# Delta-rule attention block with layer norms and a quantized gated feed-forward

A Trainium2 kernel in raw Bass, and a series of changes to it. Each change is traced through the code, then its result is given.

The kernel runs as four blocks of per-engine programs: setup folds and transposes the weights, a second block computes norms, keys and Gram matrices per sequence, a third inverts 32 by 32 lower blocks, and the last does attention and feed-forward. The first three blocks each close with `end_program()`, which clears the semaphores in `held` and runs an all-engine barrier. In the last block `overlapped` runs pass `i` with the attention of sequence `i` beside the feed-forward of sequence `i - 1`, so passes 0 and `NS` do only one half. SP loads and stores, PE multiplies into the eight banks of `ps`, ACT and DVE empty those banks, and Pool makes the normalised tiles. Counting semaphores order the engines inside a block: in a loop each pass raises a count by a fixed amount, and waiters compare it with a multiple of the pass number or of its neighbour.

## The inputs

The reference program's inputs, by name, type and shape:

~~~text
L0_attn_x: float32 [32, 512, 256]
L0_attn_dn_g: float32 [256]
L0_attn_dn_b: float32 [256]
L0_attn_gates_w: float32 [256, 768]
L0_attn_gates_b: float32 [768]
L0_attn_lr_w: float32 [256, 1]
L0_attn_lr_b: float32 [1]
L0_attn_out_w: float32 [256, 256]
L0_attn_out_b: float32 [256]
L0_attn_mn_g: float32 [256]
L0_attn_mn_b: float32 [256]
L0_attn_w1: float32 [256, 256]
L0_attn_b1: float32 [256]
L0_attn_w2: float32 [256, 256]
L0_attn_b2: float32 [256]
L0_ffn_w_gate: int32 [768, 256]
L0_ffn_w_up: int32 [768, 256]
L0_ffn_w_down: int32 [256, 768]
~~~

## The kernel

This version passes the check below. Parts that the changes do not touch are left out, as marked.

~~~python
from contextlib import ExitStack
import concourse.bass as bass
from concourse import mybir
ALU = mybir.AluOpType
ACT = mybir.ActivationFunctionType
F32 = mybir.dt.float32
F32R = mybir.dt.float32r
I32 = mybir.dt.int32
P = 128
EPS = 1e-5
QUANT = 1.0 / 127.0
SUB = 32
A0, A1, A2, S0, FG, FU, FO0, FO1 = range(8)
def wait(eng, sem, value):
    if isinstance(value, int) and value <= 0:
        return
    eng.wait_ge(sem, value)
def delta_block_kernel(nc, x, dn_g, dn_b, gates_w, gates_b, lr_w, lr_b, out_w, out_b, mn_g, mn_b,
                       w1, b1, w2, b2, w_gate, w_up, w_down, out):
    NS, T, C = x.shape
    H = w_gate.shape[0]
    TB, CB, HB = T // P, C // P, H // P
    LR, V0, WALL = 2 * C, 2 * C + 2, 3 * C + 2
    OFF = TB * P
    GCOL = {(1, 0): OFF, (3, 0): OFF + P, (3, 1): OFF + 2 * P, (3, 2): OFF + 3 * P,
            (2, 0): OFF + 4 * P, (2, 1): OFF + 5 * P}
    GW = OFF + 6 * P
    KXE = TB * C
    E_LR, E_S, E_B, E_R1, E_SH = (KXE + TB * q for q in range(5))
    KXW = KXE + 5 * TB
    NSUB = T // SUB
    GROUP = P // NSUB
    SLOTS = NS // GROUP
    QPB = P // SUB
    assert TB == 4 and CB == 2 and NS % GROUP == 0 and NS >= 3
    kx_d = nc.dram_tensor("kx_scratch", [NS, P, KXW], F32, kind="Internal").ap()
    gg_d = nc.dram_tensor("gg_scratch", [NS, P, GW], F32, kind="Internal").ap()
    low_d = nc.dram_tensor("low_scratch", [NS * NSUB, SUB * SUB], F32, kind="Internal").ap()
    inv_d = nc.dram_tensor("inv_scratch", [NS * NSUB, SUB * SUB], F32, kind="Internal").ap()
# ... lines 40 to 45 left out
    with ExitStack() as ctx:
        def sb(name, shape, dt=F32, c=ctx):
            return c.enter_context(nc.sbuf_tensor(name, shape, dt))
        held = []
        def sem(name):
            held.append(nc.alloc_semaphore(name=name))
            return held[-1]
        def sems(name, n):
            return [sem(f"{name}{k}") for k in range(n)]
        def end_program():
            nc.clear_and_free_semaphores(held)
            held.clear()
            nc.all_engine_barrier()
        ps = ctx.enter_context(nc.psum_tensor("ps", [P, 8, 512], F32))
# ... lines 60 to 84 left out
        ready = ctx.enter_context(nc.semaphore("ready"))
        with ExitStack() as sx:
# ... lines 87 to 104 left out
            wvT = sb("wvT", [P, CB, C], c=sx)
            minus = sem("minus")
            pads, loaded, ints_in = sem("pads"), sem("loaded"), sem("ints_in")
            ones_set, zeroed, diff_done, diff_bc_done = sem("ones_set"), sem("zeroed"), sem("diff_done"), sem("diff_bc_done")
# ... lines 109 to 111 left out
            with nc.Block() as block:
                @block.sync
                def _(sp):
                    sp.wait_ge(pads, 2)
                    gv = gates_w.rearrange("(k p) o -> p k o", p=P)
                    col = lambda v: v.rearrange("(k p) -> p k", p=P)
                    row = lambda v: v.rearrange("(a c) -> a c", a=1)
                    for dst, src in (
                        (wall[:, :, 0:2 * C], gv[:, :, 0:2 * C]),
                        (wall[:, :, V0:WALL], gv[:, :, 2 * C:3 * C]),
                        (wall[:, :, LR:LR + 1], lr_w.rearrange("(k p) o -> p k o", p=P)),
                        (brow[:, 0:2 * C], row(gates_b)[:, 0:2 * C]),
                        (brow[:, V0:WALL], row(gates_b)[:, 2 * C:3 * C]),
                        (brow[:, LR:LR + 1], row(lr_b)),
                        (dcol[:, 0, :], col(dn_g)), (dcol[:, 1, :], col(dn_b)),
                        (mcol[:, 0, :], col(mn_g)), (mcol[:, 1, :], col(mn_b)), (mcol[:, 2, :], col(b1)),
                        (wo[:, :, :], out_w.rearrange("(k p) o -> p k o", p=P)),
                        (w1raw[:, :, :], w1.rearrange("(k p) o -> p k o", p=P)),
                        (w2f[:, :, :], w2.rearrange("(k p) o -> p k o", p=P)),
                        (borow[:, :], row(out_b).partition_broadcast(P)),
                        (b2_bc[:, :], row(b2).partition_broadcast(P)),
                    ):
                        with nc.allow_non_contiguous_dma(reason="a few columns, once"):
                            sp.dma_start(dst, src).then_inc(loaded, 16)
                    sp.dma_start(wgi[:, :, :], w_gate.rearrange("(h p) c -> p h c", p=P)).then_inc(ints_in, 16)
                    sp.dma_start(wui[:, :, :], w_up.rearrange("(h p) c -> p h c", p=P)).then_inc(ints_in, 16)
                    sp.dma_start(wdi[:, :, :], w_down.rearrange("(k p) h -> p k h", p=P)).then_inc(ints_in, 16)
                    sp.wait_ge(loaded, 16 * 16)
                    sp.wait_ge(ints_in, 48)
                @block.gpsimd
                def _(pool):
                    pool.memset(wall[:, :, LR:V0], 0.0).then_inc(pads, 1)
                    pool.memset(brow[:, LR:V0], 0.0).then_inc(pads, 1)
                    pool.memset(ones[:, :], 1.0).then_inc(ones_set, 1)
                    pool.wait_ge(ones_set, 1)
                    pool.affine_select(out=ident[:, :], in_=ones[:, :], compare_op=ALU.is_equal, fill=0.0,
                                       base=0, pattern=[[-1, P]], channel_multiplier=1).then_inc(id_done, 1)
                    pool.memset(mask32[:, :], 0.0).then_inc(zeroed, 1)
                    pool.memset(mask64[:, :], 0.0).then_inc(zeroed, 1)
                    pool.wait_ge(zeroed, 2)
                    pool.memset(mask32[SUB:2 * SUB, 0:SUB], -1.0)
                    pool.memset(mask32[3 * SUB:4 * SUB, 2 * SUB:3 * SUB], -1.0).then_inc(minus, 1)
                    pool.wait_ge(minus, 1)
                    pool.memset(mask64[2 * SUB:4 * SUB, 0:2 * SUB], -1.0).then_inc(minus, 1)
                    pool.wait_ge(minus, 2)
                    pool.memset(eps4[:, :], EPS)
                    pool.memset(mhalf4[:, :], -0.5)
                    pool.memset(zero4[:, :], 0.0)
                    pool.memset(one4[:, :], 1.0)
                    pool.memset(x32[:, :, :], 0.0).then_inc(x32_zero, 1)
                    pool.wait_ge(x32_zero, 1)
                @block.vector
                def _(dve):
                    dve.wait_ge(ones_set, 1)
                    dve.wait_ge(loaded, 16 * 16)
                    dve.tensor_tensor(diff[:, :], dcol[:, 1, :], dcol[:, 0, :], ALU.subtract).then_inc(diff_done, 1)
                    dve.wait_ge(diff_done, 1)
                    for k in range(CB):
                        dve.tensor_scalar(diff_bc[:, k, :], ones[:, :], diff[:, k:k + 1], None,
                                          ALU.mult).then_inc(diff_bc_done, 1)
                    dve.tensor_scalar(bo_bc[:, :], borow[:, :], 1.0 / C, None, ALU.mult).then_inc(misc, 1)
                    for k in range(CB):
                        dve.tensor_scalar(w1f[:, k, :], w1raw[:, k, :], mcol[:, 0, k:k + 1], None,
                                          ALU.mult).then_inc(misc, 1)
                    dve.wait_ge(shift_done, 2)
                    for k in range(CB):
                        dve.scalar_tensor_tensor(out=wfold[:, k, :], in0=wall[:, k, :], scalar=dcol[:, 0, k:k + 1],
                                                 in1=shift[:, :], op0=ALU.mult, op1=ALU.add).then_inc(fold_done, 1)
                    dve.wait_ge(fold_done, CB)
                    dve.tensor_copy(wk[:, :, :], wfold[:, :, C:C + C + 2]).then_inc(misc, 1)
                    dve.wait_ge(b1_ps, 1)
                    dve.tensor_tensor(b1f[:, :], ps[:, 3, 0:CB], mcol[:, 2, :], ALU.add).then_inc(misc, 1)
                    dve.wait_ge(tq_ps, 1)
                    dve.tensor_copy(wqT[:, :, :].rearrange("p a b -> p (a b)"), ps[:, 4, :]).then_inc(tq_done, 1)
                    dve.wait_ge(tq_ps, 2)
                    dve.tensor_copy(wvT[:, :, :].rearrange("p a b -> p (a b)"), ps[:, 5, :]).then_inc(tq_done, 1)
                    dve.wait_ge(vo_ps, 1)
                    dve.tensor_copy(wvo[:, :, :].rearrange("p a b -> p (a b)"), ps[:, 6, :]).then_inc(vo_done, 1)
                    dve.wait_ge(ints_in, 48)
                    dve.tensor_copy(wgf[:, :, :], wgi[:, :, :]).then_inc(ints_f, 1)
                    dve.tensor_copy(wuf[:, :, :], wui[:, :, :]).then_inc(ints_f, 1)
                    dve.tensor_copy(wdf[:, :, :], wdi[:, :, :]).then_inc(ints_f, 1)
                    dve.wait_ge(misc, 5)
                @block.scalar
                def _(act):
                    act.wait_ge(shift_ps, 1)
                    act.activation(shift[:, 0:512], ps[:, 0, :], ACT.Copy, scale=1.0 / C).then_inc(shift_done, 1)
                    act.activation(shift[:, 512:WALL], ps[:, 1, 0:WALL - 512], ACT.Copy, scale=1.0 / C).then_inc(shift_done, 1)
                    g = 0
                    for dst in (wgT, wuT):
                        for k in range(CB):
                            for n in range(0, HB, 2):
                                act.wait_ge(wt_ps, g + 1)
                                act.activation(dst[:, k, n * P:(n + 2) * P], ps[:, g % 2, 0:2 * P], ACT.Copy).then_inc(wt_ev, 1)
                                g += 1
                    for n in range(HB):
                        act.wait_ge(wt_ps, g + 1)
                        act.activation(wdT[:, n, :], ps[:, g % 2, 0:C], ACT.Copy).then_inc(wt_ev, 1)
                        g += 1
                @block.tensor
                def _(pe):
                    pe.wait_ge(loaded, 16 * 16)
                    pe.wait_ge(ones_set, 1)
                    pe.wait_ge(diff_bc_done, CB)
                    for bank, lo, hi in ((0, 0, 512), (1, 512, WALL)):
                        for k in range(CB):
                            pe.matmul(ps[:, bank, 0:hi - lo], diff_bc[:, k, :], wall[:, k, lo:hi], start=(k == 0), stop=False)
                        mm = pe.matmul(ps[:, bank, 0:hi - lo], ones[0:1, :], brow[:, lo:hi], start=False, stop=True)
                    mm.then_inc(shift_ps, 1)
                    for m in range(CB):
                        for k in range(CB):
                            mm = pe.matmul(ps[:, 3, m:m + 1], w1raw[:, k, m * P:(m + 1) * P], mcol[:, 1, k:k + 1],
                                           start=(k == 0), stop=(k == CB - 1))
                    mm.then_inc(b1_ps, 1)
                    pe.wait_ge(id_done, 1)
                    pe.wait_ge(fold_done, CB)
                    for bank, c0 in ((4, 0), (5, V0)):
                        for m in range(CB):
                            for k in range(CB):
                                mm = pe.transpose(ps[:, bank, m * C + k * P:m * C + (k + 1) * P],
                                                  wfold[:, k, c0 + m * P:c0 + (m + 1) * P], ident[:, :])
                        mm.then_inc(tq_ps, 1)
                    pe.wait_ge(tq_done, 2)
                    for m in range(CB):
                        for k in range(CB):
                            mm = pe.matmul(ps[:, 6, m * C:(m + 1) * C], wvT[:, k, m * P:(m + 1) * P], wo[:, k, :],
                                           start=(k == 0), stop=(k == CB - 1))
                    mm.then_inc(vo_ps, 1)
                    pe.wait_ge(ints_f, 3)
                    pe.wait_ge(shift_done, 2)
                    g = 0
                    for src in (wgf, wuf):
                        for k in range(CB):
                            for n in range(0, HB, 2):
                                wait(pe, wt_ev, g - 1)
                                for q in range(2):
                                    mm = pe.transpose(ps[:, g % 2, q * P:(q + 1) * P], src[:, n + q, k * P:(k + 1) * P], ident[:, :])
                                mm.then_inc(wt_ps, 1)
                                g += 1
                    for n in range(HB):
                        pe.wait_ge(wt_ev, g - 1)
                        for k in range(CB):
                            mm = pe.transpose(ps[:, g % 2, k * P:(k + 1) * P], wdf[:, k, n * P:(n + 1) * P], ident[:, :])
                        mm.then_inc(wt_ps, 1)
                        g += 1
                    pe.wait_ge(wt_ev, g)
                    pe.wait_ge(vo_done, 1)
                    pe.wait_ge(x32_zero, 1)
                    pe.nop().then_inc(ready, 1)
            end_program()
        with ExitStack() as kc:
            bst = sb("bst", [P, TB, 6], c=kc)
            mv = sb("mv", [P, TB, 2], c=kc)
            lns = sb("lns", [P, 8, TB], c=kc)
            exln = sb("exln", [P, 4, TB], c=kc)
            sqj = sb("sqj", [P, TB, C], c=kc)
            ssq = sb("ssq", [P, TB], c=kc)
            rn = sb("rn", [P, TB], c=kc)
            knT = sb("knT", [P, CB, T], c=kc)
            x_in, kx_out, gg_out, low_out = sem("x_in"), sem("kx_out"), sem("gg_out"), sem("low_out")
            bn_done, mv_done, ln_done, xh_done = sems("bn_done", TB), sem("mv_done"), sem("ln_done"), sem("xh_done")
            lstep = sems("lstep", 8)
            xhT_ps, xhT_ev = sems("xhT_ps", CB), sems("xhT_ev", CB)
            k_ps, sq_done, rn_done = sems("k_ps", TB), sem("sq_done"), sem("rn_done")
            ex_done, lr_done, kn_done = sem("ex_done"), sem("lr_done"), sem("kn_done")
# ... lines 277 to 288 left out
            with nc.Block() as block:
                def sp_stores(sp, n):
# ... lines 291 to 295 left out
                    for a in range(QPB):
                        sp.dma_start(low_v[n][a], gg[a * SUB:(a + 1) * SUB, 0:OFF].rearrange("p (j c) -> p j c", c=P)
                                     [:, :, a * SUB:(a + 1) * SUB]).then_inc(low_out, 16)
                @block.sync
                def _(sp):
                    sp.dma_start(xt[:, :, :], x_v[0]).then_inc(x_in, 16)
                    sp.wait_ge(xh_done, 1)
                    sp.dma_start(xt[:, :, :], x_v[1]).then_inc(x_in, 16)
                    with sp.Fori(0, NS - 2) as i:
                        sp.wait_ge(xh_done, i + 2)
                        sp.dma_start(xt[:, :, :], x_v[i + 2]).then_inc(x_in, 16)
                        sp_stores(sp, i)
                    sp_stores(sp, NS - 2)
                    sp_stores(sp, NS - 1)
                    sp.wait_ge(kx_out, 16 * NS)
                    sp.wait_ge(gg_out, 16 * NS)
                    sp.wait_ge(low_out, 16 * QPB * NS)
                def stats(dve, n):
                    dve.wait_ge(x_in, 16 * (n + 1))
                    wait(dve, ln_done, n)
                    for j in range(TB):
                        dve.bn_stats(bst[:, j, :], xt[:, j, :]).then_inc(bn_done[j], 1)
                    for j in range(TB):
                        dve.wait_ge(bn_done[j], n + 1)
                        dve.wait_ge(ready, 1)
                        agg = dve.bn_aggr(mv[:, j, :], bst[:, j, :])
                    agg.then_inc(mv_done, 1)
                def dve_g(dve, n):
                    dve.wait_ge(g_ps[1], n + 1)
                    wait(dve, gg_out, 16 * n)
                    dve.tensor_copy(gg[:, gparts[1][1]:gparts[1][2]], ps[:, G1, :]).then_inc(g_ev[1], 1)
                def dve_body(dve, i, prev, more):
                    dve.wait_ge(xhT_ps[1], i + 1)
                    wait(dve, k_ps[TB - 1], i)
                    dve.tensor_copy(xhT[:, 1, :], ps[:, T1, :]).then_inc(xhT_ev[1], 1)
                    dve.wait_ge(ln_done, i + 1)
                    wait(dve, kx_out, 16 * i)
                    dve.tensor_copy(kx[:, E_S:KXW], exln[:, :, :].rearrange("p q j -> p (q j)")).then_inc(ex_done, 1)
                    if prev:
                        dve.wait_ge(knT_ps[1], i)
# ... lines 336 to 343 left out
                    wait(dve, knT_ps[1], i)
                    dve.tensor_tensor(kx3, ps[:, K0:K0 + TB, 0:C], rn[:, :].unsqueeze(2).broadcast_to([P, TB, C]),
                                      ALU.mult).then_inc(kn_done, 1)
                    if prev:
                        dve_g(dve, i - 1)
                @block.vector
                def _(dve):
                    stats(dve, 0)
                    piped(dve_body, lambda e: (
                        e.wait_ge(knT_ps[1], NS),
                        e.tensor_copy(knT[:, 1, :], ps[:, G1, :]).then_inc(knT_ev[1], 1),
                        dve_g(e, NS - 1)))(dve)
# ... lines 356 to 378 left out
                def _(act):
                    piped(act_body, lambda e: (
                        e.wait_ge(knT_ps[0], NS),
                        e.activation(knT[:, 0, :], ps[:, G0, :], ACT.Copy).then_inc(knT_ev[0], 1),
                        act_g(e, NS - 1)))(act)
                def norms(pool, n):
                    m, v = mv[:, :, 0], mv[:, :, 1]
                    L = [lns[:, q, :] for q in range(8)]
                    s_, b_, r1, sh = (exln[:, q, :] for q in range(4))
                    steps = [(L[0], v, eps4[:, :], ALU.add), (r1, L[0], mhalf4[:, :], ALU.pow),
                             (L[1], r1, r1, ALU.mult), (L[2], L[1], v, ALU.mult), (L[3], L[2], eps4[:, :], ALU.add),
                             (L[4], L[3], mhalf4[:, :], ALU.pow), (s_, L[4], r1, ALU.mult),
                             (L[5], s_, m, ALU.mult)]
                    pool.wait_ge(mv_done, n + 1)
                    wait(pool, ex_done, n)
                    wait(pool, xh_done, n)
                    for q, (o, a, b, op) in enumerate(steps):
                        pool.tensor_tensor(o, a, b, op).then_inc(lstep[q], 1)
                        pool.wait_ge(lstep[q], n + 1)
                    pool.tensor_tensor(b_, one4[:, :], L[5], ALU.subtract)
                    pool.tensor_tensor(L[6], m, r1, ALU.mult).then_inc(ln_half, 1)
                    pool.wait_ge(ln_half, n + 1)
                    pool.tensor_tensor(sh, zero4[:, :], L[6], ALU.subtract).then_inc(ln_done, 1)
                def make_xh(pool, n):
                    pool.wait_ge(ln_done, n + 1)
                    for k in range(CB):
                        wait(pool, xhT_ps[k], n)
                    pool.wait_ge(ready, 1)
                    for j in range(TB):
                        op = pool.tensor_scalar(xh[:, j, :], xt[:, j, :], exln[:, 0, j:j + 1], exln[:, 1, j:j + 1],
                                                ALU.mult, ALU.add)
                    op.then_inc(xh_done, 1)
                ln_half = sem("ln_half")
                def pool_body(pool, i, prev, more):
                    if more:
                        norms(pool, i + 1)
                    pool.wait_ge(sq_done, i + 1)
                    wait(pool, kn_done, i)
                    pool.tensor_tensor(rn[:, :], ssq[:, :], mhalf4[:, :], ALU.pow).then_inc(rn_done, 1)
                    if more:
                        make_xh(pool, i + 1)
                @block.gpsimd
                def _(pool):
                    norms(pool, 0)
                    make_xh(pool, 0)
                    piped(pool_body, lambda e: None)(pool)
# ... lines 425 to 466 left out
                def _(pe):
                    piped(pe_body, lambda e: (
                        pe_knT(e, NS - 1), pe_gram(e, NS - 1)))(pe)
            end_program()
        with ExitStack() as ic:
# ... lines 472 to 478 left out
            with nc.Block() as block:
                @block.sync
                def _(sp):
                    sp.dma_start(low[:, :, :], low_lane).then_inc(low_in, 16)
                    sp.wait_ge(subd, SUB - 1)
                    sp.dma_start(inv_lane, inv[:, :, :]).then_inc(inv_out, 16)
                    sp.wait_ge(inv_out, 16)
                @block.vector
                def _(dve):
                    dve.memset(inv[:, :, :], 0.0).then_inc(inv_zero, 1)
                    dve.wait_ge(inv_zero, 1)
                    dve.memset(inv[:, :, 0:SUB * SUB:SUB + 1], 1.0).then_inc(inv_one, 1)
                    dve.wait_ge(inv_one, 1)
                    dve.wait_ge(low_in, 16)
                    for j in range(SUB - 1):
                        n, w = SUB - 1 - j, j + 1
                        t4 = tmp[:, :, 0:n * w].rearrange("p s (r c) -> p s r c", c=w)
                        if j:
                            dve.wait_ge(subd, j)
                        dve.tensor_tensor(t4, low4[:, :, j + 1:SUB, j:j + 1].broadcast_to([P, SLOTS, n, w]),
                                          inv4[:, :, j:j + 1, 0:w].broadcast_to([P, SLOTS, n, w]),
                                          ALU.mult).then_inc(prod, 1)
                        dve.wait_ge(prod, j + 1)
                        dve.tensor_tensor(inv4[:, :, j + 1:SUB, 0:w], inv4[:, :, j + 1:SUB, 0:w], t4,
                                          ALU.subtract).then_inc(subd, 1)
            end_program()
        with ExitStack() as mc:
            def mb(name, shape, dt=F32):
                return sb(name, shape, dt, c=mc)
# ... lines 508 to 555 left out
            def diag(j):
                return gg[:, j * P:(j + 1) * P]
            def blk(j):
                return slice(j * P, (j + 1) * P)
            def overlapped(body):
                def run(eng):
                    body(eng, 0, True, False)
                    with eng.Fori(1, NS) as i:
                        body(eng, i, True, True)
                    body(eng, NS, False, True)
                return run
            with nc.Block() as block:
                def pe_transposes(pe, banks, src, done):
                    for k in range(CB):
                        for j in range(TB):
                            mm = pe.transpose(ps[:, banks[k], blk(j)], src[:, j, blk(k)], ident[:, :])
                        mm.then_inc(done[k], 1)
                def pe_zstep(pe, i, j):
                    pe.wait_ge(w_ev[j], i + 1)
# ... lines 575 to 585 left out
                def pe_bt(pe, i, j):
# ... lines 587 to 590 left out
                    if j == 0:
                        mm.then_inc(bt_ps, 1)
                def pe_square(pe, bank, lhs, rhs, done):
                    for m in range(CB):
                        for k in range(CB):
                            mm = pe.matmul(ps[:, bank, m * C:(m + 1) * C], lhs[:, k, blk(m)], rhs[:, k, :],
                                           start=(k == 0), stop=(k == CB - 1))
                    mm.then_inc(done, 1)
                def pe_tokens(pe, bank, half, lhs, rhs, done):
                    for q in range(2):
                        for k in range(CB):
                            mm = pe.matmul(ps[:, bank, q * C:(q + 1) * C], lhs[:, k, blk(2 * half + q)], rhs[:, k, :],
                                           start=(k == 0), stop=(k == CB - 1))
                    mm.then_inc(done, 1)
                def pe_ffn(pe, i, h):
                    if h == 0:
# ... lines 607 to 611 left out
                    for w, bank, done in ((wgT, FG, gate_ps[h]), (wuT, FU, up_ps[h])):
                        if bank == FU and h:
                            pe.wait_ge(hf_ev[h - 1], i)
                        for k in range(CB):
                            for part in (x3h, x3l):
                                mm = pe.matmul(ps[:, bank, :], w[:, k, blk(h)], part[:, k, :],
                                               start=(k == 0 and part is x3h), stop=(k == CB - 1 and part is x3l))
                        mm.then_inc(done, 1)
                def pe_down(pe, i, half):
                    if half == 0:
# ... lines 622 to 630 left out
                    mm.then_inc(fo_ps[half], 1)
                def pe_body(pe, i, att, ffn):
                    if ffn:
                        pe.wait_ge(xh2_done, i)
# ... lines 635 to 739 left out
                def _(pe):
                    overlapped(pe_body)(pe)
                def act_ffn(act, i, h):
                    act.wait_ge(gate_ps[h], i)
                    wait(act, hf_ev[h - 2 if h >= 2 else HB - 2 + h], i if h >= 2 else i - 1)
                    act.activation(sg[:, h % 2, :], ps[:, FG, :], ACT.Silu, scale=QUANT).then_inc(sg_ev[h], 1)
                def act_hh(act, i, h):
                    act.wait_ge(hf_ev[h], i)
                    wait(act, fo_ps[1], i - 1)
                    act.activation(hh[:, h, :], hf[:, h % 2, :], ACT.Copy).then_inc(hh_ev[h], 1)
                def act_z(act, i, j):
                    act.wait_ge(z_ps[j], i + 1)
                    wait(act, bt_ps, i)
                    act.activation(z[:, j, :], ps[:, A1, 0:C], ACT.Copy).then_inc(z_ev[j], 1)
                def act_body(act, i, att, ffn):
                    if ffn:
                        act.wait_ge(t2_ps[0], i)
                        act.activation(xh2T[:, 0, :], ps[:, FO0, :], ACT.Copy).then_inc(t2_ev[0], 1)
                    if att:
                        act.wait_ge(xT_ps, i + 1)
                        act.activation(xT32[:, :, :].rearrange("p j c -> p (j c)"), ps[:, A2, :], ACT.Copy).then_inc(xT_ev, 1)
                    if ffn:
                        for m in range(CB):
# ... lines 763 to 765 left out
                            act.activation(h1[:, m, :], ps[:, FG + m, :], ACT.Relu, bias=b1f[:, m:m + 1]).then_inc(h1_ev[m], 1)
                    if att:
                        act.wait_ge(ht_ps[0], i + 1)
                        wait(act, y_ps[1], i)
# ... lines 770 to 772 left out
                    if ffn:
                        for k in range(CB):
                            act.wait_ge(t3_ps[k], i)
                            act.activation(x3h[:, k, :], ps[:, FO0 + k, :], ACT.Copy).then_inc(x3h_ev[k], 1)
                    if att:
                        act_z(act, i, 1)
                    if ffn:
                        act_ffn(act, i, 0)
                        act_hh(act, i, 0)
                        act_ffn(act, i, 1)
                    if att:
                        act_z(act, i, 0)
                    if ffn:
                        act_hh(act, i, 1)
                        act_ffn(act, i, 2)
                        act_hh(act, i, 2)
                    if att:
                        act.wait_ge(bt_ps, i + 1)
                        act.activation(bt[:, :, :].rearrange("p k c -> p (k c)"), ps[:, A2, :], ACT.Copy).then_inc(bt_ev, 1)
                    if ffn:
                        act_ffn(act, i, 3)
                        act_hh(act, i, 3)
                    if att:
                        act.wait_ge(e_ps, i + 1)
                        act.activation(e_[:, :, :].rearrange("p k c -> p (k c)"), ps[:, A0, :], ACT.Copy).then_inc(e_ev, 1)
# ... lines 798 to 803 left out
                def _(act):
                    overlapped(act_body)(act)
                def masked(dve, mask, src_ps, done, i):
                    dve.wait_ge(src_ps, i + 1)
                    if mask is mask64:
                        dve.wait_ge(xT64_ps, i + 1)
                    else:
                        wait(dve, x128_ps, i)
                    dve.tensor_tensor(p1[:, :, :], ps[:, A0, :].rearrange("p (j c) -> p j c", c=P),
                                      mask[:, :].unsqueeze(1).broadcast_to([P, TB, P]), ALU.mult).then_inc(done, 1)
                def plus(dve, dst, bank, src, src_ps, done, i):
                    dve.wait_ge(src_ps, i + 1)
                    dve.tensor_tensor(dst[:, :, :], ps[:, bank, :].rearrange("p (j c) -> p j c", c=P), src[:, :, :],
                                      ALU.add).then_inc(done, 1)
                def dve_w(dve, i, j):
                    dve.wait_ge(w_ps[j], i + 1)
                    dve.scalar_tensor_tensor(out=wt[:, j, :], in0=kx3[:, j, :], scalar=kx[:, E_LR + j:E_LR + j + 1],
                                             in1=ps[:, A0, 0:C], op0=ALU.mult, op1=ALU.subtract).then_inc(w_ev[j], 1)
                def dve_stats(dve, n_done, bst_, mv_, bns, mvd):
                    for j in range(TB):
                        dve.wait_ge(bns[j], n_done)
                        dve.wait_ge(ready, 1)
                        agg = dve.bn_aggr(mv_[:, j, :], bst_[:, j, :])
                    agg.then_inc(mvd, 1)
                def dve_x2(dve, i, half):
                    dve.wait_ge(mo_ps[half], i)
                    if half == 0:
                        dve.wait_ge(xa_done, i)
                        wait(dve, ot_ev[1], i - 1)
                        wait(dve, ln3_done, i - 1)
                    for j in (2 * half, 2 * half + 1):
                        dve.scalar_tensor_tensor(out=x2[:, j, :], in0=xa2[:, j, :], scalar=shf[:, j:j + 1],
                                                 in1=ps[:, FO0 + half, (j % 2) * C:(j % 2 + 1) * C],
                                                 op0=ALU.add, op1=ALU.add).then_inc(x2_ev[j], 1)
                    for j in (2 * half, 2 * half + 1):
                        dve.wait_ge(x2_ev[j], i)
                        dve.bn_stats(bs3[:, j, :], x2[:, j, :]).then_inc(bn3[j], 1)
                def dve_up(dve, i, h):
# ... lines 842 to 846 left out
                    dve.tensor_tensor(hf[:, h % 2, :], ps[:, FU, :], sg[:, h % 2, :], ALU.mult).then_inc(hf_ev[h], 1)
                def dve_body(dve, i, att, ffn):
                    if ffn:
                        dve.wait_ge(t2_ps[1], i)
                        dve.tensor_copy(xh2T[:, 1, :], ps[:, FO1, :]).then_inc(t2_ev[1], 1)
                    if att:
                        masked(dve, mask32, p32_ps, p32_ev, i)
                        dve.wait_ge(kx_in, (i + 1) * 16)
                        wait(dve, z_ps[3], i)
                        dve.tensor_scalar(wt[:, 3, :], kx3[:, 3, :], kx[:, E_LR + 3:E_LR + 4], None,
# ... lines 857 to 859 left out
                    if ffn:
                        dve_x2(dve, i, 0)
                    if att:
                        masked(dve, mask64, p64_ps, p64_ev, i)
                    if ffn:
                        dve_x2(dve, i, 1)
                        dve_stats(dve, i, bs3, mv3, bn3, mv3_done)
                    if att:
                        plus(dve, x128, A1, x64, x128_ps, x128_ev, i)
                        dve.wait_ge(ht_ps[1], i + 1)
# ... lines 870 to 873 left out
                    if ffn:
# ... lines 875 to 878 left out
                        dve_up(dve, i, 0)
                    if att:
                        dve_w(dve, i, 0)
                    if ffn:
                        for h in range(1, 5):
                            dve_up(dve, i, h)
                    if att:
                        dve.wait_ge(m2_ps, i + 1)
                        dve.tensor_tensor(m2[:, :, :], ps[:, A1, :].rearrange("p (k c) -> p k c", c=C),
                                          bo_bc[:, :].unsqueeze(1).broadcast_to([P, CB, C]), ALU.add).then_inc(m2_ev, 1)
                    if ffn:
                        dve_up(dve, i, 5)
                    if att:
                        dve.wait_ge(xin, (i + 1) * 16)
                        wait(dve, xh2_done, i)
                        wait(dve, xa_done, i)
                        wait(dve, ln2_done, i)
                        for j in range(TB):
                            if j % 2 == 0:
                                dve.wait_ge(y_ps[j // 2], i + 1)
                            dve.scalar_tensor_tensor(out=a0[:, j, :], in0=xt[:, j, :], scalar=kx[:, E_R1 + j:E_R1 + j + 1],
                                                     in1=ps[:, (A0, A2)[j // 2], (j % 2) * C:(j % 2 + 1) * C],
                                                     op0=ALU.mult, op1=ALU.add).then_inc(a0_ev[j], 1)
                        for j in range(TB):
                            dve.wait_ge(a0_ev[j], i + 1)
                            dve.bn_stats(bs2[:, j, :], a0[:, j, :]).then_inc(bn2[j], 1)
                        dve_stats(dve, i + 1, bs2, mv2, bn2, mv2_done)
                    if ffn:
                        wait(dve, out_st, 16 * (i - 1))
                        for half in range(2):
                            dve.wait_ge(fo_ps[half], i)
                            dve.scalar_tensor_tensor(
                                out=ot[:, 2 * half:2 * half + 2, :].rearrange("p j c -> p (j c)"), in0=ps[:, FO0 + half, :],
                                scalar=QUANT * QUANT, in1=x2[:, 2 * half:2 * half + 2, :].rearrange("p j c -> p (j c)"),
                                op0=ALU.mult, op1=ALU.add).then_inc(ot_ev[half], 1)
                @block.vector
                def _(dve):
                    overlapped(dve_body)(dve)
                def pool_norm(pool, n_done, mv_, ls, sc, steps, mvd, done):
                    pool.wait_ge(mvd, n_done)
                    pool.tensor_tensor(ls[:, 0, :], mv_[:, :, 1], eps4[:, :], ALU.add).then_inc(steps[0], 1)
                    pool.wait_ge(steps[0], n_done)
                    pool.tensor_tensor(sc[:, 0, :], ls[:, 0, :], mhalf4[:, :], ALU.pow).then_inc(steps[1], 1)
                    pool.wait_ge(steps[1], n_done)
                    pool.tensor_tensor(ls[:, 1, :], sc[:, 0, :], mv_[:, :, 0], ALU.mult).then_inc(steps[2], 1)
                    pool.wait_ge(steps[2], n_done)
                    pool.tensor_tensor(sc[:, 1, :], zero4[:, :], ls[:, 1, :], ALU.subtract).then_inc(done, 1)
                def pool_scale(pool, n_done, dst, src, scale, shift, made):
                    pool.wait_ge(made, n_done)
                    pool.wait_ge(ready, 1)
                    for j in range(TB):
                        op = pool.tensor_scalar(dst[:, j, :], src[:, j, :], scale[:, j:j + 1], shift[:, j:j + 1],
                                                ALU.mult, ALU.add)
                    return op
                def pool_body(pool, i, att, ffn):
                    if att:
                        pool.wait_ge(xin, (i + 1) * 16)
                        pool.wait_ge(kx_in, (i + 1) * 16)
                        for k in range(CB):
                            wait(pool, ht_ps[k], i)
                        wait(pool, bt_ps, i)
                        pool.wait_ge(ready, 1)
                        for j in range(TB):
                            op = pool.tensor_scalar(xh[:, j, :], xt[:, j, :], kx[:, E_S + j:E_S + j + 1],
                                                    kx[:, E_B + j:E_B + j + 1], ALU.mult, ALU.add)
                        op.then_inc(xhm_done, 1)
                    if ffn:
                        pool_norm(pool, i, mv3, ls3, sc3, l3, mv3_done, ln3_done)
                        for k in range(CB):
                            wait(pool, t3_ps[k], i - 1)
                        pool_scale(pool, i, xh3, x2, sc3[:, 0, :], sc3[:, 1, :], ln3_done).then_inc(xh3_done, 1)
                    if att:
                        wait(pool, xa_done, i)
                        pool.tensor_tensor(xa[:, :, :], xt[:, :, :], b2_bc[:, :].unsqueeze(1).broadcast_to([P, TB, C]),
                                           ALU.add).then_inc(xb_done, 1)
                    if ffn:
                        for h in range(HB):
                            pool.wait_ge(hh_ev[h], i)
                            wait(pool, fo_ps[1], i - 1)
                            pool.tensor_tensor(hl[:, h, :], hf[:, h % 2, :], hh[:, h, :].bitcast(F32),
                                               ALU.subtract).then_inc(hl_ev[h], 1)
                    if att:
                        pool_norm(pool, i + 1, mv2, ls2, sc2, l2, mv2_done, ln2_done)
                        for k in range(CB):
                            wait(pool, t2_ps[k], i)
                        pool_scale(pool, i + 1, xh2, a0, sc2[:, 0, :], sc2[:, 1, :], ln2_done).then_inc(xh2_done, 1)
                        for j in range(TB):
                            wait(pool, x2_ev[j], i)
                        pool.wait_ge(xb_done, i + 1)
                        pool.tensor_tensor(shf[:, :], kx[:, E_SH:E_SH + TB], zero4[:, :], ALU.add).then_inc(sh_done, 1)
                        pool.tensor_tensor(xa2[:, :, :], xa[:, :, :], a0[:, :, :], ALU.add).then_inc(xa_done, 1)
                @block.gpsimd
                def _(pool):
                    overlapped(pool_body)(pool)
                def load_inv(sp, n):
                    for a in range(QPB):
                        sp.dma_start(x32[a * SUB:(a + 1) * SUB, :, a * SUB:(a + 1) * SUB], inv_v[n][a]).then_inc(inv_in, 16)
                def load_next(sp, n):
                    sp.wait_ge(x64_ev, n)
                    load_inv(sp, n)
# ... lines 979 to 983 left out
                    sp.wait_ge(w_ev[0], n)
                    sp.dma_start(kx[:, :], kx_d[n]).then_inc(kx_in, 16)
                    sp.wait_ge(xb_done, n)
                    sp.dma_start(xt[:, :, :], x_v[n]).then_inc(xin, 16)
                def store_out(sp, n):
                    sp.wait_ge(ot_ev[0], n + 1)
                    sp.wait_ge(ot_ev[1], n + 1)
                    sp.dma_start(out_v[n], ot[:, :, :]).then_inc(out_st, 16)
                @block.sync
                def _(sp):
                    load_inv(sp, 0)
                    sp.dma_start(gg[:, :], gg_d[0]).then_inc(gg_in, 16)
                    sp.dma_start(kx[:, :], kx_d[0]).then_inc(kx_in, 16)
                    sp.dma_start(xt[:, :, :], x_v[0]).then_inc(xin, 16)
                    load_next(sp, 1)
                    with sp.Fori(1, NS - 1) as i:
                        load_next(sp, i + 1)
                        store_out(sp, i - 1)
                    store_out(sp, NS - 2)
                    store_out(sp, NS - 1)
                    sp.wait_ge(out_st, 16 * NS)
_INS = ['L0_attn_x', 'L0_attn_dn_g', 'L0_attn_dn_b', 'L0_attn_gates_w', 'L0_attn_gates_b', 'L0_attn_lr_w',
        'L0_attn_lr_b', 'L0_attn_out_w', 'L0_attn_out_b', 'L0_attn_mn_g', 'L0_attn_mn_b', 'L0_attn_w1', 'L0_attn_b1',
        'L0_attn_w2', 'L0_attn_b2', 'L0_ffn_w_gate', 'L0_ffn_w_up', 'L0_ffn_w_down']
def kernel(**inputs):
# ... lines 1009 to 1014 left out
    for name in _INS:
        a = _np.ascontiguousarray(inputs[name])
        arrays[f"in_{name}_dram"] = a
        args.append(nc.dram_tensor(f"in_{name}_dram", a.shape, _mybir.dt.from_np(a.dtype), kind="ExternalInput").ap())
    shape = arrays["in_L0_attn_x_dram"].shape
    args.append(nc.dram_tensor("out_0_dram", shape, _mybir.dt.float32, kind="ExternalOutput").ap())
# ... lines 1021 to 1024 left out
~~~

## The check

Each version is built for the chip and then run in the instruction-level simulator with its race detector on. The run must end, and the outputs must be finite and agree with the reference within bounds. A version can fail by a data race (a PSUM bank conflict among them), a semaphore race, a deadlock, NaN or inf, wrong values, a read of memory that it has not written, or a refusal by the build. The simulator fills memory that was never written with NaN and refuses most reads of bytes that still belong to an earlier tile.

## Change 1, to the kernel above

~~~diff
--- before.py
+++ after.py
@@ -316,8 +316,8 @@
                     for j in range(TB):
                         dve.bn_stats(bst[:, j, :], xt[:, j, :]).then_inc(bn_done[j], 1)
                     for j in range(TB):
+                        dve.wait_ge(ready, 1)
                         dve.wait_ge(bn_done[j], n + 1)
-                        dve.wait_ge(ready, 1)
                         agg = dve.bn_aggr(mv[:, j, :], bst[:, j, :])
                     agg.then_inc(mv_done, 1)
                 def dve_g(dve, n):
@@ -400,10 +400,10 @@
                     pool.wait_ge(ln_half, n + 1)
                     pool.tensor_tensor(sh, zero4[:, :], L[6], ALU.subtract).then_inc(ln_done, 1)
                 def make_xh(pool, n):
-                    pool.wait_ge(ln_done, n + 1)
+                    pool.wait_ge(ready, 1)
                     for k in range(CB):
                         wait(pool, xhT_ps[k], n)
-                    pool.wait_ge(ready, 1)
+                    pool.wait_ge(ln_done, n + 1)
                     for j in range(TB):
                         op = pool.tensor_scalar(xh[:, j, :], xt[:, j, :], exln[:, 0, j:j + 1], exln[:, 1, j:j + 1],
                                                 ALU.mult, ALU.add)
@@ -821,8 +821,8 @@
                                              in1=ps[:, A0, 0:C], op0=ALU.mult, op1=ALU.subtract).then_inc(w_ev[j], 1)
                 def dve_stats(dve, n_done, bst_, mv_, bns, mvd):
                     for j in range(TB):
+                        dve.wait_ge(ready, 1)
                         dve.wait_ge(bns[j], n_done)
-                        dve.wait_ge(ready, 1)
                         agg = dve.bn_aggr(mv_[:, j, :], bst_[:, j, :])
                     agg.then_inc(mvd, 1)
                 def dve_x2(dve, i, half):
@@ -914,7 +914,9 @@
                 @block.vector
                 def _(dve):
                     overlapped(dve_body)(dve)
-                def pool_norm(pool, n_done, mv_, ls, sc, steps, mvd, done):
+                def pool_norm(pool, n_done, read, n_read, mv_, ls, sc, steps, mvd, done):
+                    for k in range(CB):
+                        wait(pool, read[k], n_read)
                     pool.wait_ge(mvd, n_done)
                     pool.tensor_tensor(ls[:, 0, :], mv_[:, :, 1], eps4[:, :], ALU.add).then_inc(steps[0], 1)
                     pool.wait_ge(steps[0], n_done)
@@ -924,8 +926,8 @@
                     pool.wait_ge(steps[2], n_done)
                     pool.tensor_tensor(sc[:, 1, :], zero4[:, :], ls[:, 1, :], ALU.subtract).then_inc(done, 1)
                 def pool_scale(pool, n_done, dst, src, scale, shift, made):
+                    pool.wait_ge(ready, 1)
                     pool.wait_ge(made, n_done)
-                    pool.wait_ge(ready, 1)
                     for j in range(TB):
                         op = pool.tensor_scalar(dst[:, j, :], src[:, j, :], scale[:, j:j + 1], shift[:, j:j + 1],
                                                 ALU.mult, ALU.add)
@@ -933,24 +935,21 @@
                 def pool_body(pool, i, att, ffn):
                     if att:
                         pool.wait_ge(xin, (i + 1) * 16)
-                        pool.wait_ge(kx_in, (i + 1) * 16)
+                        wait(pool, xa_done, i)
+                        pool.tensor_tensor(xa[:, :, :], xt[:, :, :], b2_bc[:, :].unsqueeze(1).broadcast_to([P, TB, C]),
+                                           ALU.add).then_inc(xb_done, 1)
+                        pool.wait_ge(ready, 1)
                         for k in range(CB):
                             wait(pool, ht_ps[k], i)
                         wait(pool, bt_ps, i)
-                        pool.wait_ge(ready, 1)
+                        pool.wait_ge(kx_in, (i + 1) * 16)
                         for j in range(TB):
                             op = pool.tensor_scalar(xh[:, j, :], xt[:, j, :], kx[:, E_S + j:E_S + j + 1],
                                                     kx[:, E_B + j:E_B + j + 1], ALU.mult, ALU.add)
                         op.then_inc(xhm_done, 1)
                     if ffn:
-                        pool_norm(pool, i, mv3, ls3, sc3, l3, mv3_done, ln3_done)
-                        for k in range(CB):
-                            wait(pool, t3_ps[k], i - 1)
+                        pool_norm(pool, i, t3_ps, i - 1, mv3, ls3, sc3, l3, mv3_done, ln3_done)
                         pool_scale(pool, i, xh3, x2, sc3[:, 0, :], sc3[:, 1, :], ln3_done).then_inc(xh3_done, 1)
-                    if att:
-                        wait(pool, xa_done, i)
-                        pool.tensor_tensor(xa[:, :, :], xt[:, :, :], b2_bc[:, :].unsqueeze(1).broadcast_to([P, TB, C]),
-                                           ALU.add).then_inc(xb_done, 1)
                     if ffn:
                         for h in range(HB):
                             pool.wait_ge(hh_ev[h], i)
@@ -958,9 +957,7 @@
                             pool.tensor_tensor(hl[:, h, :], hf[:, h % 2, :], hh[:, h, :].bitcast(F32),
                                                ALU.subtract).then_inc(hl_ev[h], 1)
                     if att:
-                        pool_norm(pool, i + 1, mv2, ls2, sc2, l2, mv2_done, ln2_done)
-                        for k in range(CB):
-                            wait(pool, t2_ps[k], i)
+                        pool_norm(pool, i + 1, t2_ps, i, mv2, ls2, sc2, l2, mv2_done, ln2_done)
                         pool_scale(pool, i + 1, xh2, a0, sc2[:, 0, :], sc2[:, 1, :], ln2_done).then_inc(xh2_done, 1)
                         for j in range(TB):
                             wait(pool, x2_ev[j], i)
~~~

The change reorders waits before `bn_aggr`, `make_xh` and `pool_scale`, moves the `t3_ps` and `t2_ps` waits into `pool_norm`, and moves the `xa` add ahead of the `xh` loop. Two things are to be checked: whether `xt` stays intact until its last reader although `xb_done` now rises before `xh` is made, and whether every wait moved earlier in the Pool stream can be met there.

`xt` has three readers per pass. The `xh` loop and the DVE's `a0` loop read `kx` in the same instructions (`E_S`, `E_B`, `E_R1`). In `load_next` the `kx` load is issued before `sp.wait_ge(xb_done, n)` and the `xt` load after it. The kernel above therefore holds `kx` for those readers without SP's wait on `xb_done`, and the unchanged waits that do so precede the `xt` load too; no other count that Pool raises has moved ahead of the `xh` loop. The third reader, the `xa` add, raises `xb_done` itself. `xt` stays intact.

`wait(pool, xa_done, i)` asks for Pool's own last add of pass `i - 1`, which is also the last reader of `xa`. `ready` is outside `held` and stays 1. ACT passes its `t3_ps[k]` waits before `act_hh`, so Pool, having met `hh_ev[h]` in pass `i - 1`, finds `t3_ps[k]` at `i - 1`. Likewise `hh_ev[h]` at `i` follows ACT's wait on `t2_ps[0]` and, through `hf_ev[h]`, the DVE's on `t2_ps[1]`. The remaining swaps have no instruction between their waits. Every moved wait can be met.

Verdict: it passes the check.

Result: the version passed the check.

## Change 2, to the kernel above

~~~diff
--- before.py
+++ after.py
@@ -933,7 +933,10 @@
                 def pool_body(pool, i, att, ffn):
                     if att:
                         pool.wait_ge(xin, (i + 1) * 16)
-                        pool.wait_ge(kx_in, (i + 1) * 16)
+                        wait(pool, xa_done, i)
+                        pool.tensor_tensor(xa[:, :, :], xt[:, :, :], b2_bc[:, :].unsqueeze(1).broadcast_to([P, TB, C]),
+                                           ALU.add).then_inc(xb_done, 1)
+                        pool.wait_ge(ready, 1)
                         for k in range(CB):
                             wait(pool, ht_ps[k], i)
                         wait(pool, bt_ps, i)
~~~

The change replaces the `kx_in` wait in the final block's `pool_body` with an `xa_done` wait, an `xa` add that increments `xb_done`, and a `ready` wait. Two things are to be checked: whether the `xh` loop reads `kx` only after its load has landed, and whether the `xb_done` count per pass matches what `load_next` and the later `xb_done` wait expect.

The `xh` loop now has only `xin` behind its read of `kx`. SP issues the `kx` load before the `xt` load, at the block's start and in `load_next`, and both fill 128 partitions over 16 engines. The Trainium skill's page "DMA: Bandwidth & Descriptors" says that an engine's increment lands after that engine's earlier writes, so `xin` covers `kx`.

The old `xa` add stays further down, so each pass has two adds with `.then_inc(xb_done, 1)`. Pass 0 leaves 2 where `load_next(sp, 1)` and `pool.wait_ge(xb_done, i + 1)` expect 1. Pool's wait stands after both adds.

The fault is between the adds. In pass 0 the `xa_done`, `ht_ps` and `bt_ps` waits are no waits, `ready` dates from setup, and Pool does not wait on `xb_done` there. The second add writes all of `xa` with the first not known complete: a data race. On a chip each Q7 core would write the same sums to its own partitions twice, so that overlap alone would do no harm.

Verdict: it fails with a data race.

Result: the version failed with a data race.

~~~text
RaceCondition: Single-core race (core 0)
WRITE(xa) without proper synchronization with prior op WRITE(xa) which is Pool instruction #533, but this WRITE is only synchronized with Pool instructions through #532.
Prior Instruction I-1972 :  PL TensorTensor wait:S[xin]>=16 out=[dt.float32@xa_set:[[1024, 128], [1, 1024]]] in=[dt.float32@xt_set:[[1024, 128], [1, 1024]], dt.float32@b2_bc_set:[[256, 128], [0, 4], [1, 256]]] op=AluOpType.add  update:S[xb_done]++1
Current Instruction I-1979 :  PL TensorTensor out=[dt.float32@xa_set:[[1024, 128], [1, 1024]]] in=[dt.float32@xt_set:[[1024, 128], [1, 1024]], dt.float32@b2_bc_set:[[256, 128], [0, 4], [1, 256]]] op=AluOpType.add  update:S[xb_done]++1
~~~

## Change 3, on top of change 1

~~~diff
--- before.py
+++ after.py
@@ -150,10 +150,8 @@
                     pool.memset(mask64[:, :], 0.0).then_inc(zeroed, 1)
                     pool.wait_ge(zeroed, 2)
                     pool.memset(mask32[SUB:2 * SUB, 0:SUB], -1.0)
-                    pool.memset(mask32[3 * SUB:4 * SUB, 2 * SUB:3 * SUB], -1.0).then_inc(minus, 1)
-                    pool.wait_ge(minus, 1)
-                    pool.memset(mask64[2 * SUB:4 * SUB, 0:2 * SUB], -1.0).then_inc(minus, 1)
-                    pool.wait_ge(minus, 2)
+                    pool.memset(mask32[3 * SUB:4 * SUB, 2 * SUB:3 * SUB], -1.0)
+                    pool.memset(mask64[2 * SUB:4 * SUB, 0:2 * SUB], -1.0)
                     pool.memset(eps4[:, :], EPS)
                     pool.memset(mhalf4[:, :], -0.5)
                     pool.memset(zero4[:, :], 0.0)
~~~

The change drops both `minus` increments and both `minus` waits, leaving the three -1.0 memsets of `mask32` and `mask64` in sequence without waits between them. Two things are to be checked: whether each -1.0 memset is ordered after the zero fill it overwrites and needs no order against the other two, and whether all three have landed before `masked` reads the masks.

`pool.wait_ge(zeroed, 2)` stays, so both zero fills are complete before any -1.0 memset. The three memsets cover partitions 32 to 63 of `mask32`, 96 to 127 of `mask32`, and 64 to 127 of `mask64`; their bytes are disjoint. The Q7 cores take 16 partitions each, counted from an instruction's first one. In the second memset core 0 writes partitions 96 to 111. In the third, which starts at 64, core 2 writes those same partitions.

The Trainium skill's page "GPSIMD Engine Reference" says that consecutive Pool instructions are no barrier between cores. Core 2 has no share of the second memset, so it can start the third while core 0 is still writing. With the `minus` wait gone nothing keeps two cores off the same 16 partitions: a serialization hazard, reported as a race.

The full-height `eps4` memset behind them meets `mask64` in the same way, but later in the stream. The reads in `masked` lie beyond three `end_program()` barriers and are not what breaks.

Verdict: it fails with a data race.

Result: the version failed with a data race.

~~~text
RaceCondition: Serialization hazard (Pool instruction with Q7 core 0 writing SBUF partitions 96-111 then Pool instruction with Q7 core 2 writing SBUF partitions 96-111): the earlier instruction is Pool instruction #13 and engine Pool is only synchronized with Pool instructions through #11 when the current instruction issues; two Q7 cores both reading, or both writing, the same 16 SBUF partitions at the same time can corrupt data and hang the Pool engine (seen on trn2 hardware). Make the Pool engine wait for the earlier instruction's completion before it issues the current one.
Earlier instruction:
I-85 :  PL Memset out=[dt.float32@mask32_set+12352:[[128, 32], [1, 32]]] mode=Const constant=3212836864 
Current instruction:
I-86 :  PL Memset out=[dt.float32@mask64_set+8192:[[128, 64], [1, 64]]] mode=Const constant=3212836864 
~~~
